# Windowed cross-attention followed by a top-2 mixture-of-experts feed-forward layer

A Trainium2 kernel in raw Bass, and a series of changes to it. Each change is traced through the code, then its result is given.

The kernel handles four blocks of 512 tokens. `schedule()` makes one list, `steps`, that every engine walks in the same order, each running only the branches that name its work: the tensor engine makes scores, products and transposes in PSUM banks, the scalar and vector engines empty them, and the sync engine issues DMAs. The bank `PM` is shared by many small jobs: the tensor engine increments `pm_full` after each use, and the engine that empties the bank increments `pm_free`. Expert weights pass through the eight slots of `WRAW`, where the vector engine scans each chunk for its largest magnitude, so that the weights can be scaled by powers of two and split into pairs of fp16 values. After attention, tokens are sent to expert regions in DRAM, processed in 39 tiles, scattered back and summed into the output.

## The inputs

The reference program's inputs, by name, type and shape:

~~~text
x: float32 [4, 512, 256]
ctx_1024: float32 [4, 512, 256]
g_xattn: float32 [1]
g_ffn: float32 [1]
L0_xattn_W_proj: float32 [256, 256]
L0_xattn_b_proj: float32 [256]
L0_ffn_Wg: float32 [8, 256]
L0_ffn_W1: float32 [8, 512, 256]
L0_ffn_W2: float32 [8, 512, 256]
L0_ffn_W3: float32 [8, 256, 512]
~~~

## The kernel

This version passes the check below. Parts that the changes do not touch are left out, as marked.

~~~python
from contextlib import ExitStack
import numpy as np
import concourse.bass as bass
from concourse import mybir
F32 = mybir.dt.float32
BF16 = mybir.dt.bfloat16
F16 = mybir.dt.float16
U32 = mybir.dt.uint32
I32 = mybir.dt.int32
ALU = mybir.AluOpType
ACT = mybir.ActivationFunctionType
AX = mybir.AxisListType
P = 128
B, T, D = 4, 512, 256
H, HD, WINDOW = 16, 16, 64
E, FI, TOPK = 8, 512, 2
NTOK = B * T
TPB = T // P
NT = NTOK // P
DB, FB = D // P, FI // P
EPS = 1e-5
Q_SCALE = 1.0 / HD ** 0.5
QUAD = 32
BAND = QUAD + 2 * WINDOW
PARTS = 6 * HD
ROWS = PARTS + 3
GROUP = 4
NG = H // GROUP
SLOTS_OF = (((0, 1, 2), (3, 5), (4,)), ((2, 3, 4), (1, 5), (0,)))
NEG = -1e30
REGION = NTOK + P
NTILES = NTOK * TOPK // P + E - 1
SPARE = E - 1
ROW = D + 2
CHUNK = DB * FI
NCHUNKS = 3 * E
STAGES = (0, 1, 2, 0, 1, 2, 0, 1, 3, 4, 5, 6, 2, 0, 1, 3)
def stage_of(i):
    n = i - E
    before = [m for m in range(n) if STAGES[m] == STAGES[n]]
    return STAGES[n], len(before) + 1, before[-1] + E if before else (E - 1 if STAGES[n] == 2 else None)
X_SCALE = 2.0 ** 11
SPLIT_ORDER = ([(0, e) for e in range(E)] + [(w, e) for w in (1, 2) for e in range(E // 2)] +
               [(w, e) for w in (1, 2) for e in range(E // 2, E)])
SLOTS = TOPK * NTOK
C_ID, C_MS, C_MT = 0, P, P + 3 * BAND
C_UP = C_MT + 2 * P
C_ONE = C_UP + P
NCB = C_ONE + P
C_IOTA, C_REG = NCB, NCB + E
C_TILE = C_REG + E
C_DEST = C_TILE + NTILES
C_P = C_DEST + NT
NCF = C_P + 1
SHEADS = [(0, 3), (3, 3), (6, 3), (9, 3), (12, 2), (14, 2)]
NS = len(SHEADS)
P_BUFS = 3
PAIR = 2
# ... lines 59 to 76 left out
    c[:, C_ONE:C_ONE + P] = 1.0
    c[:, C_IOTA:C_IOTA + E] = np.arange(E)
    c[:, C_REG:C_REG + E] = np.arange(E) * REGION
    c[:, C_TILE:C_TILE + NTILES] = np.arange(NTILES)
    c[:, C_DEST:C_DEST + NT] = TOPK * (np.arange(NT)[None, :] * P + p[:, None])
    c[:, C_P] = p
    pad = np.zeros((E + SPARE, P, ROW), np.float32)
    pad[:, :, D] = SLOTS + np.arange(E + SPARE)[:, None] * P + p[None, :]
    return c, pad
SCAN_UNIT = ((6, 7, 8, 9, 10, 11, 12, 13), (0, 1, 1, 2, 2, 3, 3, 4), (0, 1, 1, 2, 2, 3, 3, 4))
LOAD_UNIT = ((6, 7, 8, 9, 10, 11, 12, 13), (6, 7, 8, 9, 10, 11, 12, 13))
PREPARE = {2: ["ln1"], 3: ["xn"], 4: ["qturn"], 13: ["kpart1"], 14: ["ksplit", "qpart1"], 15: ["qsplit"]}
def prepare(b, names):
    made = {"kpart1": ("part1", b, 0), "ksplit": ("split", b, 0), "qpart1": ("part1", b, 1), "qsplit": ("split", b, 1)}
    return [made.get(name, (name, b)) for name in names]
def schedule():
    steps = [("ln1", 0), ("part1", 0, 0), ("split", 0, 0), ("stack", 0, 0), ("xn", 0), ("vcopy", 0), ("qturn", 0),
             ("part1", 0, 1), ("split", 0, 1), ("stack", 0, 1), ("ln1", 1), ("xn", 1)]
    between = {2: [("part1", 1, 0)], 6: [("split", 1, 0), ("stack", 1, 0), ("vcopy", 1)],
               10: [("qturn", 1), ("part1", 1, 1)], 13: [("split", 1, 1), ("stack", 1, 1)]}
    for u in range(NS * TPB):
        steps += [("smax", 0, u)] + between.get(u, [])
    steps += [("mrow", 0), ("mturn", 0)]
    splits = 0
    for b in range(B):
        first, last = (1, 12) if b == 0 else (5, 13)
        taken = 0
        for v in range(4 * NG):
            due = taken
            if b + 1 < B and first <= v:
                due = min(NS * TPB, -(-NS * TPB * (v + 1 - first) // (last - first)))
            banks = [("smax", b + 1, u) for u in range(taken, due)]
            taken = due
            steps.append(("score", b, v, 0))
            if b == B - 1 and splits:
                steps.append(("wlow", splits - 1))
            steps += banks[0:1]
            steps.append(("score", b, v, 1))
            steps += banks[1:2]
            if v >= 1:
                steps.append(("pv", b, v - 1))
                if v % 4 == 0:
                    steps.append(("yout", b, v // 4 - 1))
                if v % 4 == 1 and v > 1:
                    steps.append(("yturn", b, v // 4 - 1))
                    steps.append(("ynorm", b, v // 4 - 1))
# ... lines 123 to 126 left out
            if b > 0:
                steps += post(b - 1, v)
            if 2 <= b + 1 < B and v == 0:
                steps += [("stack", b + 1, 0), ("stack", b + 1, 1), ("vcopy", b + 1)]
            if b + 1 < B and v == last - 1:
                steps.append(("mrow", b + 1))
            if b + 1 < B and v == last:
                steps.append(("mturn", b + 1))
            if b < B - 1:
                steps += [("wscan", E * b + e) for e in range(E) if SCAN_UNIT[b][e] == v]
                if b < B - 2:
                    steps += [("wload", E * (b + 1) + e) for e in range(E) if LOAD_UNIT[b][e] == v]
                if b == B - 2:
                    steps += {15: [("wpower",)]}.get(v, [])
            else:
                steps += {0: [("wturn",)], 1: [("wcast",)]}.get(v, [])
                if v >= 2:
                    steps.append(("whigh", splits))
                    splits += 1
            if b + 2 < B:
                steps += prepare(b + 2, PREPARE.get(v, []))
    steps.append(("pv", B - 1, 4 * NG - 1))
    steps.append(("yout", B - 1, NG - 1))
    b = B - 1
    highs, lows = iter(range(splits, NCHUNKS)), iter(range(splits - 1, NCHUNKS))
    last = [("yturn", b, NG - 1), "high", ("ynorm", b, NG - 1), ("pturn", b, 0), ("pturn", b, 1), "high", "low", "low",
            ("proj", b, 0), "high", "low", ("proj", b, 1), ("ln2", b), "high", "low", ("xn2", b), "high", ("gturn", b, 0),
            ("gturn", b, 1), "high", "low", ("gate", b, 0), ("gate", b, 1), ("top2", b, 0), ("rank", b, 0),
            ("gates", b, 0), "high", "low", ("top2", b, 1), ("rank", b, 1), ("gates", b, 1), ("send", b, 0),
            ("send", b, 1), ("table",)]
    for step in last:
        steps.append(("whigh", next(highs)) if step == "high" else ("wlow", next(lows)) if step == "low" else step)
    steps += [("whigh", i) for i in highs] + [("wlow", i) for i in lows]
    return steps
def routed(b, part):
    if b == B - 1:
        return TPB // 2 * part, TPB // 2 * (part + 1), b + part
    return 0, TPB, b
def post(b, v):
    steps = [[], [("yturn", b, NG - 1), ("ynorm", b, NG - 1)], [("pturn", b, 0)], [("proj", b, 0), ("pturn", b, 1)],
             [("proj", b, 1)], [("ln2", b)], [("xn2", b)], [("gturn", b, 0)], [("gate", b, 0)], [("gturn", b, 1)],
             [("gate", b, 1)], [("top2", b, 0)], [("rank", b, 0), ("gates", b, 0), ("send", b, 0)]]
    return steps[v] if v < len(steps) else []
def build(nc, x, ctx_in, ctx_t, g_xattn, g_ffn, wp, bp, wg, w1, w2, w3, cst, pad, ones, out, xs, yt):
# ... lines 171 to 175 left out
    with ExitStack() as stack:
        def sb(name, shape, dt=F32):
            return stack.enter_context(nc.sbuf_tensor(name, shape, dt))
        def bank(name, n=1):
            return stack.enter_context(nc.psum_tensor(name, [P, 512 * n], F32))
        def sem(name):
            return stack.enter_context(nc.semaphore(name))
        CF, CB = sb("CF", [P, NCF]), sb("CB", [P, NCB], BF16)
        X = sb("X", [P, NT, D])
        C = sb("C", [P, 2, TPB, D])
        VA = sb("VA", [P, 2, TPB, H, 2 * HD])
        XN = sb("XN", [P, TPB, DB, HD, H // DB])
        PART = sb("PART", [P, 2, 3, DB, T], BF16)
        RES = sb("RES", [P, DB, T])
        QS = sb("QS", [P, 2, H, T], BF16)
        KS = sb("KS", [P, 2, H, T], BF16)
        PR = sb("PR", [P, P_BUFS, GROUP, 2 * P])
        W1S = sb("W1S", [P, 1 + E, CHUNK])
        CT = W1S[:, 0, :].rearrange("p (b t) -> p b t", b=DB)
        WRAW = W1S[:, 1:1 + E, :]
        WP, WG, BT = sb("WP", [P, DB, D]), sb("WG", [P, DB, E]), sb("BT", [P, D])
        YS = sb("YS", [P, T])
        YN = sb("YN", [P, TPB, D])
        YR = sb("YR", [P, TPB, GROUP])
        TS = sb("TS", [P, 2, DB, P])
        XR = sb("XR", [P, TPB, TOPK, ROW])
        XRH = [XR[:, :, k, 0:D].bitcast(F16) for k in range(TOPK)]
# ... lines 203 to 205 left out
        VE, RS, HALF = sb("VE", [P, 2, TPB]), sb("RS", [P, B, TPB]), sb("HALF", [P, TPB])
        VE2, RS2 = sb("VE2", [P, TPB]), sb("RS2", [P, TPB])
        GT = sb("GT", [P, 2])
        TG = sb("TG", [P, 2])
        MX, MR = sb("MX", [P, 2, TPB, H]), sb("MR", [P, TPB, H])
        MS = sb("MS", [P, TPB, 3, H], BF16)
        MT = sb("MT", [3 * H, 2, T], BF16)
        SC = sb("SC", [P, TPB, E])
        M8, I8 = sb("M8", [P, TPB, 8]), sb("I8", [P, TPB, 8], U32)
        IDF = sb("IDF", [P, TPB, TOPK])
        OH = sb("OH", [P, TOPK, TPB, E])
        PICK = sb("PICK", [P, TPB, E])
        AB, AC = sb("AB", [P, TPB, E], BF16), sb("AC", [P, TPB + 1, E], BF16)
        DF = sb("DF", [P, TPB])
        EX = sb("EX", [P, TPB])
        G2 = sb("G2", [P, TPB, TOPK])
        SLOT, HIT = sb("SLOT", [P, TPB, E]), sb("HIT", [P, TPB, E])
        POSF, POS = sb("POSF", [P, TPB, TOPK]), sb("POS", [P, TPB, TOPK], U32)
        MXW, MW = sb("MXW", [P, 3, E]), sb("MW", [P, 3])
        WE = sb("WE", [P, 3], I32)
        EM, DG = sb("EM", [3, 1]), sb("DG", [3, 3])
        WE2 = sb("WE2", [P, 3])
        UP = sb("UP", [P, 3], I32)
        DOWN = sb("DOWN", [P, 3])
        IDH = sb("IDH", [P, P], F16)
        PPOS = sb("PPOS", [1, E], I32)
        CNT, TIL, END = sb("CNT", [P, E]), sb("TIL", [P, E], I32), sb("END", [P, E])
        TILF, ONE8 = sb("TILF", [P, E]), sb("ONE8", [P, E])
        PAST, BEF = sb("PAST", [1, NTILES, E]), sb("BEF", [1, NTILES, E])
        TE, TB, TR = sb("TE", [1, NTILES]), sb("TB", [1, NTILES]), sb("TR", [1, NTILES])
        TX = sb("TX", [1, 2, NTILES], I32)
        DI = sb("DI", [P, 4], U32)
        WF = [W1S[:, :, :].rearrange("p e i -> p (e i)").bitcast(F16),
# ... lines 239 to 241 left out
        STAGE = [C[:, 0, :, :].rearrange("p t d -> p (t d)"), C[:, 1, :, :].rearrange("p t d -> p (t d)"),
                 W1S[:, E, :]] + [arena[:, CHUNK * i:CHUNK * (i + 1)] for i in range(4)]
        SIL = arena[:, 0:2 * FI].rearrange("p (n i) -> p n i", n=2)
        HS = arena[:, 2 * FI:4 * FI].rearrange("p (n i) -> p n i", n=2)
        HH = arena[:, 4 * FI:6 * FI].bitcast(F16).rearrange("p (n s i) -> p n s i", n=2, s=2)
        HT = arena[:, 6 * FI:8 * FI].bitcast(F16).rearrange("p (n s b t) -> p n s b t", n=2, s=2, b=FB)
        arena2 = PR[:, :, :, :].rearrange("p a h t -> p (a h t)")
        XI = arena2[:, 0:4 * ROW].rearrange("p (n r) -> p n r", n=4)
        YO = arena2[:, 4 * ROW:4 * ROW + 4 * D].rearrange("p (n d) -> p n d", n=4)
        XT = arena2[:, 4 * ROW + 4 * D:4 * ROW + 6 * D].bitcast(F16).rearrange("p (n s b t) -> p n s b t", n=2, s=2, b=DB)
        PAD = PART[:, :, :, :, :].rearrange("p s n b t -> p (s n b t)").bitcast(F32)[:, 0:E * ROW].rearrange(
            "p (e r) -> p e r", e=E)
        YC = W1S[:, 0:NT * TOPK * D // CHUNK, :].rearrange("p e i -> p (e i)").rearrange("p (t k d) -> p t k d", t=NT, k=TOPK)
        PT = [bank("PT0"), bank("PT1")]
        PS = [bank("PS0"), bank("PS1")]
        PK = [bank("PK0"), bank("PK1")]
        PY = bank("PY")
        PM = bank("PM")
        tail = {("pturn", B - 1, 0): PT[0], ("pturn", B - 1, 1): PT[1], ("proj", B - 1, 0): PS[0],
                ("proj", B - 1, 1): PS[1], ("gturn", B - 1, 0): PK[0], ("gturn", B - 1, 1): PK[1],
                ("gate", B - 1, 0): PM, ("gate", B - 1, 1): PY,
                ("rank", B - 1, 0): PT[0], ("rank", B - 1, 1): PT[1]}
        for half in range(2):
            tail["pturn", B - 2, half] = tail["gturn", B - 2, half] = PT[half]
            tail["proj", B - 2, half] = tail["gate", B - 2, half] = PS[half]
        tail_ts = [TS, RES[:, :, :].rearrange("p b t -> p (b t)")[:, 0:2 * D].rearrange(
            "p (t b q) -> p t b q", t=2, b=DB)]
        def bank_of(step):
            return tail.get(step, PM)
        def ts_of(step):
            return tail_ts[step[2]] if step in tail else TS
        P1, P2 = [PT[0], PS[0]], [PT[1], PS[1]]
        PHT, PXT, PYO = PK, PM, PY
        const_in = sem("const_in")
# ... lines 276 to 315 left out
        def raw(i):
            w, e = SPLIT_ORDER[i]
            return WRAW[:, e, :] if w == 0 else STAGE[stage_of(i)[0]]
        def keys_of(t, j):
            lo = P * t + QUAD * j - WINDOW
            return max(0, -lo), min(BAND, T - lo), lo
        def queries_of(kt):
            lo, hi = max(0, P * kt - WINDOW), min(T, P * kt + P + WINDOW)
            return lo, hi, lo - (P * kt - WINDOW)
        @block.sync
        def _(sp):
            def pad_rows():
                sp.wait_ge(pad_in, 16)
                sp.wait_ge(ends_ready, 1)
                for e in range(E):
                    row = sp.value_load(PPOS[0:1, e:e + 1], min_val=e * REGION, max_val=e * REGION + NTOK)
                    sp.dma_start(xs[bass.ds(row, P), :], PAD[:, e, :]).then_inc(spare_out, 16)
            sp.dma_start(X[:, 0:TPB, :], x[0:T, :].rearrange("(t p) d -> p t d", p=P)).then_inc(x_in[0], 16)
            sp.dma_start(CT[:, :, :], ctx_t[:, :, 0:T]).then_inc(ct_in[0], 16)
            sp.dma_start(CF[:, :], cst[:, :]).then_inc(const_in, 16)
            sp.dma_start(C[:, 0, :, :], ctx_in[0:T, :].rearrange("(t p) d -> p t d", p=P)).then_inc(ctx_in_ready[0], 16)
            sp.dma_start(KS[PARTS:ROWS, :, :, :].rearrange("p a h t -> p (a h t)").bitcast(I32), ones
                         ).then_inc(ones_in, 16)
            sp.dma_start(GT[:, 0:1], g_xattn.partition_broadcast(P)).then_inc(small_in, 16)
            sp.dma_start(GT[:, 1:2], g_ffn.partition_broadcast(P)).then_inc(small_in, 16)
            sp.dma_start(BT[:, :], bp.partition_broadcast(P)).then_inc(small_in, 16)
            for step in steps:
                if step[0] == "wload":
                    i = step[1]
                    sp.wait_ge(w_scanned, i - E + 1)
                    sp.dma_start(WRAW[:, i % E], (w2, w3, w1)[i // E][:, i % E].rearrange(
                        "p b i -> p (b i)")).then_inc(w_raw_in[i % E], 16)
                elif step[0] == "wturn":
                    for side in range(2):
                        sp.wait_ge(stack_in[side], 96 * B)
                    sp.dma_start(PAD[:, :, :], pad[0:E].rearrange("e p r -> p e r")).then_inc(pad_in, 16)
                elif step[0] == "whigh":
                    i = step[1]
                    w, e = SPLIT_ORDER[i]
# ... lines 355 to 363 left out
                    sp.dma_start(STAGE[stage], (w1, w2, w3)[w][:, e].rearrange(
                        "p b i -> p (b i)")).then_inc(stage_in[stage], 16)
                if step[0] == "split" and step[2] == 0 and step[1] + 1 < B:
                    b = step[1]
                    sp.wait_ge(parts_ready[0], 2 * b + 1)
# ... lines 369 to 393 left out
                elif step[0] == "mturn":
                    b = step[1]
                    sp.wait_ge(pm_free, pm_use[step])
                    if b >= 2:
                        sp.wait_ge(k_ready, 32 * (b - 1))
# ... lines 399 to 412 left out
            def load(j, r):
                row = sp.value_load(TX[0:1, 0, bass.ds(j, 1)], min_val=0, max_val=(E * REGION + (SPARE - 1) * P))
                sp.dma_start(XI[:, r, :], xs[bass.ds(row, P), :]).then_inc(xi_in[r], 16)
            def reload(j, r):
                sp.wait_ge(f_dest, j - 3)
                sp.wait_ge(f_yo, j - 3)
                load(j, r)
# ... lines 420 to 436 left out
            def chain(ins):
                done[0] += 1
                ins.then_inc(pool_step, 1)
                pool.wait_ge(pool_step, done[0])
# ... lines 441 to 485 left out
            def scatter(j, r):
                pool.wait_ge(f_dest, j + 1)
                pool.wait_ge(f_yo, j + 1)
                pool.sem_inc(tile_admitted, 1)
                pool.indirect_dma_start(yt[:, :], bass.IndirectOffsetOnAxis(DI[:, r:r + 1], 0),
                                        YO[:, r, :], None).then_inc(f_sent[r], 16)
            with pool.Fori(0, NTILES // 4) as i:
                for r in range(4):
                    scatter(4 * i + r, r)
            for r in range(NTILES % 4):
                scatter(NTILES // 4 * 4 + r, r)
        @block.scalar
        def _(act):
            for step in steps:
                kind = step[0]
                if kind in ("pturn", "gturn") and step[1] < B - 2:
                    act.wait_ge(pm_full, pm_use[step])
                    nc.scalar.activation(TS[:, :, :, :], PM[:, :].rearrange("p (t b q) -> p t b q", t=2, b=DB),
                                         ACT.Copy).then_inc(pm_free, 1)
                if kind == "part1":
                    b, side = step[1:]
                    if b:
                        act.wait_ge(stack_in[side], 96 * b)
                    if side == 0:
                        act.wait_ge(ct_in[b], 16)
                        nc.scalar.activation(PART[:, 0, 0, :, :], CT[:, :, :], ACT.Copy).then_inc(part1_ready[0], 1)
                    else:
                        act.wait_ge(q_turned, 4 * (b + 1))
                        for blk in range(DB):
                            last = nc.scalar.activation(PART[:, 1, 0, blk, :], PT[blk][:, :], ACT.Copy)
                        last.then_inc(part1_ready[1], 1)
                    if (b, side) == (0, 0):
                        act.wait_ge(small_in, 16 * 3)
                        nc.scalar.activation(TG[:, :], GT[:, :], ACT.Tanh).then_inc(tanh_done, 1)
                elif kind == "score":
# ... lines 521 to 524 left out
                    if n >= P_BUFS and pair == 0:
                        act.wait_ge(pv_done, n - P_BUFS + 1)
                    act.wait_ge(k_ready, 2 * n + pair + 1)
                    nc.scalar.activation(
                        PR[:, n % P_BUFS, 2 * pair:2 * pair + 2, 0:w],
                        PK[pair][:, 0:2 * w].rearrange("p (h q) -> p h q", h=2),
                        ACT.Exp).then_inc(exp_ready, 1)
                elif kind == "yout":
                    b, g = step[1:]
                    act.wait_ge(pv_done, 16 * b + 4 * g + 4)
                    if b + g > 0:
                        before = 4 * b + g - 1
                        act.wait_ge(pm_free, pm_use["yturn", before // NG, before % NG])
                    nc.scalar.activation(YS[:, :], PY[:, :], ACT.Copy).then_inc(y_out, 1)
                elif kind == "gturn":
                    b, k = step[1:]
                    act.wait_ge(xn2_ready, 4 * (b + 1))
                    nc.scalar.activation(XRH[k][:, :, 0:D], XN2, ACT.Copy, scale=X_SCALE).then_inc(xhigh_ready, 1)
                elif kind == "whigh":
                    i = step[1]
                    w, e = SPLIT_ORDER[i]
                    if i == 0:
                        act.wait_ge(scales_ready, 1)
                    if i == E:
                        act.wait_ge(k_ready, 32 * (B - 1))
                    if i == 2 * E:
                        act.wait_ge(k_ready, 32 * B)
                    if w == 0:
                        if i >= 1:
                            act.wait_ge(w_low, i)
                    else:
                        act.wait_ge(stage_in[stage_of(i)[0]], 16 * stage_of(i)[1])
                    nc.scalar.activation(WF[w][:, 2 * CHUNK * e:2 * CHUNK * e + CHUNK], raw(i), ACT.Copy,
                                         scale=UP[:, w:w + 1].bitcast(F32)).then_inc(w_high, 1)
                elif kind == "top2":
                    t0, t1, n = routed(*step[1:])
                    act.wait_ge(diff_ready, n + 1)
                    nc.scalar.activation(EX[:, t0:t1], DF[:, t0:t1], ACT.Exp).then_inc(ediff_ready, 1)
            def turn_x(j, r):
                act.wait_ge(f_xt, j + 1)
                nc.scalar.activation(XT[:, r % 2, :, :, :], PXT[:, 0:D].bitcast(F16).rearrange(
                    "p (s b t) -> p s b t", s=2, b=DB), ACT.Copy).then_inc(f_xts, 1)
            def silu(j, r):
                act.wait_ge(f_h1, j + 1)
                nc.scalar.activation(SIL[:, r % 2, :], P1[r % 2][:, :], ACT.Silu, scale=DOWN[:, 0:1]).then_inc(f_sil, 1)
            def high(j, r, again=True):
                act.wait_ge(f_hs, j + 1)
                if again:
                    act.wait_ge(f_ht, j - 1)
                nc.scalar.activation(HH[:, r % 2, 0, :], HS[:, r % 2, :], ACT.Copy).then_inc(f_high, 1)
            turn_x(0, 0)
            turn_x(1, 1)
# ... lines 577 to 594 left out
            for g in range(NT // PAIR):
                act.wait_ge(sum_ready, g + 1)
                act.dma_start(out[g * PAIR * P:(g + 1) * PAIR * P, :].rearrange("(t p) d -> p t d", p=P),
                              X[:, PAIR * g:PAIR * (g + 1), :]).then_inc(out_done, 16)
        @block.vector
        def _(dve):
            done = [0]
            use = [0]
            def chain(ins):
                done[0] += 1
                ins.then_inc(dve_step, 1)
                dve.wait_ge(dve_step, done[0])
            def pm_used():
                use[0] += 1
                dve.wait_ge(pm_full, use[0])
            def table():
                nc.vector.tensor_tensor(PPOS[:, :], CNT[0:1, :], CF[0:1, C_REG:C_REG + E], ALU.add).then_inc(ends_ready, 1)
# ... lines 612 to 628 left out
            for step in steps:
# ... lines 630 to 691 left out
                elif kind == "mturn":
                    b = step[1]
                    pm_used()
                    if b >= 2:
                        dve.wait_ge(mrow_in[b % 2], 16)
                    nc.vector.tensor_copy(MT[:, b % 2, :], PM[0:3 * H, 0:T // 2].bitcast(BF16)
                                          ).then_inc(pm_free, 1)
                elif kind == "ynorm":
                    b, g = step[1:]
                    pm_used()
                    y = PM[:, :].rearrange("p (t h c) -> p t h c", t=TPB, h=GROUP)
                    chain(nc.vector.reciprocal(YR[:, :, :], y[:, :, :, HD]))
                    nc.vector.tensor_tensor(
                        YN[:, :, g * 64:(g + 1) * 64].rearrange("p t (h c) -> p t h c", h=GROUP),
                        y[:, :, :, 0:HD], YR[:, :, :].unsqueeze(3).to_broadcast([P, TPB, GROUP, HD]),
                        ALU.mult).then_inc(pm_free, 1)
                elif kind in ("pturn", "gturn") and step[1] < B - 2:
                    use[0] += 1
                elif kind in ("pturn", "gturn"):
                    pm_used()
                    nc.vector.tensor_copy(ts_of(step)[:, :, :, :], bank_of(step)[:, :].rearrange("p (t b q) -> p t b q", t=2, b=DB)
                                          ).then_inc(pm_free, 1)
                elif kind == "proj":
                    b, half = step[1:]
                    i = 4 * b + 2 * half
                    pm_used()
                    nc.vector.scalar_tensor_tensor(
                        out=X[:, i:i + 2, :], in0=bank_of(step)[:, :].rearrange("p (t d) -> p t d", t=2), scalar=TG[:, 0:1],
                        in1=X[:, i:i + 2, :], op0=ALU.mult, op1=ALU.add).then_inc(pm_free, 1)
                    dve.wait_ge(pm_free, use[0])
                elif kind == "ln2":
                    b = step[1]
# ... lines 724 to 739 left out
                elif kind == "wscan":
                    i = step[1]
                    dve.wait_ge(w_raw_in[i % E], 16 * (i // E + 1))
                    nc.vector.tensor_reduce(MXW[:, (i // E + 1) % 3, i % E:i % E + 1], WRAW[:, i % E], AX.X, ALU.max,
                                            apply_absolute_value=True).then_inc(w_scanned, 1)
                elif kind == "wpower":
                    dve.wait_ge(w_scanned, NCHUNKS)
                    chain(nc.vector.tensor_reduce(MW[:, :], MXW[:, :, :], AX.X, ALU.max))
                    chain(nc.vector.tensor_scalar(MW[:, :], MW[:, :], 2.0 ** -30, None, ALU.max))
                    nc.vector.tensor_scalar(WE[:, :], MW[:, :].bitcast(I32), 0x7F800000, None,
                                            ALU.bitwise_and).then_inc(w_power, 1)
                elif kind == "wturn":
                    pm_used()
                    nc.vector.tensor_reduce(EM[:, :], PM[0:3, 0:P], AX.X, ALU.max).then_inc(pm_free, 1)
                    dve.wait_ge(pm_free, use[0])
                    nc.vector.tensor_scalar(DG[:, :], CF[0:3, C_ID:C_ID + 3], EM[:, 0:1], None,
                                            ALU.mult).then_inc(em_ready, 1)
                elif kind == "wcast":
                    pm_used()
                    nc.vector.tensor_copy(WE2[:, :], PM[:, 0:3]).then_inc(pm_free, 1)
                    dve.wait_ge(pm_free, use[0])
                    chain(nc.vector.tensor_scalar(UP[:, :], WE2[:, :].bitcast(I32), -1.0,
                                                  float((2 * 127 + 14) << 23), ALU.mult, ALU.add))
# ... lines 763 to 779 left out
                elif kind == "gate":
# ... lines 781 to 787 left out
                    nc.vector.tensor_copy(SC[:, 2 * half:2 * half + 2, :],
                                          bank_of(step)[:, 0:2 * E].rearrange("p (t e) -> p t e", t=2)).then_inc(pm_free, 1)
                    dve.wait_ge(pm_free, use[0])
                elif kind == "top2":
                    b = step[1]
# ... lines 793 to 833 left out
                elif kind == "rank":
# ... lines 835 to 841 left out
                    nc.vector.tensor_tensor(SLOT[:, t0:t1, :], bank_[:, 0:nt * E].rearrange("p (t e) -> p t e", t=nt),
                                            reg, ALU.add).then_inc(pm_free, 1)
                    dve.wait_ge(pm_free, use[0])
                    for k in range(TOPK):
                        chain(nc.vector.tensor_tensor(HIT[:, t0:t1, :], OH[:, k, t0:t1, :], SLOT[:, t0:t1, :], ALU.mult))
# ... lines 847 to 850 left out
            def product(j, r, again=True):
                dve.wait_ge(f_sil, j + 1)
                dve.wait_ge(f_h2, j + 1)
                if again:
                    dve.wait_ge(f_low, j - 1)
                nc.vector.scalar_tensor_tensor(out=HS[:, r % 2, :], in0=P2[r % 2][:, :], scalar=DOWN[:, 1:2],
                                               in1=SIL[:, r % 2, :], op0=ALU.mult, op1=ALU.mult).then_inc(f_hs, 1)
                dve.wait_ge(f_high, j + 1)
                nc.vector.tensor_tensor(HH[:, r % 2, 1, :], HS[:, r % 2, :], HH[:, r % 2, 0, :],
                                        ALU.subtract).then_inc(f_low, 1)
            def turn_h(j, r):
                dve.wait_ge(f_ht, j + 1)
                nc.vector.tensor_copy(HT[:, r % 2, :, :, :], PHT[r % 2][:, :].bitcast(F16).rearrange(
                    "p (s b t) -> p s b t", s=2, b=FB)).then_inc(f_hts, 1)
            def gated(j, r):
                dve.wait_ge(xi_in[r], xin(j, r))
                nc.vector.tensor_copy(DI[:, r:r + 1], XI[:, r, D:D + 1]).then_inc(f_dest, 1)
                dve.wait_ge(f_y, j + 1)
                nc.vector.tensor_scalar(YO[:, r, :], PYO[:, 0:D], XI[:, r, D + 1:D + 2], DOWN[:, 2:3],
                                        ALU.mult, ALU.mult).then_inc(f_yo, 1)
            def xin(j, r):
                return 4 * (j - r) + 16
            def step_of(j, r, wait_sent, again=True):
                turn_h(j, r)
                product(j + 1, r + 1, again)
                if wait_sent:
                    dve.wait_ge(f_sent[r % 4], 4 * (j - r % 4))
                gated(j, r % 4)
# ... lines 879 to 888 left out
            dve.wait_ge(f_sent[j % 4], 4 * (j - j % 4))
            gated(j, j % 4)
            for g in range(NT // PAIR):
                dve.wait_ge(yc_in[g], 16)
                xt, yk = X[:, PAIR * g:PAIR * (g + 1), :], YC[:, PAIR * g:PAIR * (g + 1), :, :]
                chain(nc.vector.tensor_tensor(xt, xt, yk[:, :, 0, :], ALU.add))
                nc.vector.tensor_tensor(xt, xt, yk[:, :, 1, :], ALU.add).then_inc(sum_ready, 1)
        @block.tensor
        def _(pe):
            use, last_use = [0], [0]
            def pm_take():
                if last_use[0]:
                    pe.wait_ge(pm_free, last_use[0])
                use[0] += 1
                last_use[0] = use[0]
            def keep_warm(n):
                for _ in range(n):
                    nc.tensor.matmul(PY[:, :], ident_b, CB[:, 0:512], start=True, stop=True)
            pe.wait_ge(const_in, 16)
            for step in steps:
                kind = step[0]
                if kind == "qturn":
                    b = step[1]
                    if b:
                        pe.wait_ge(parts_ready[1], 2 * b - 1)
                    for t in range(TPB):
                        pe.wait_ge(xn_ready, 4 * b + t + 1)
                        for blk in range(DB):
                            last = nc.tensor.transpose(PT[blk][:, t * P:(t + 1) * P],
                                                       XN[:, t, blk, :, :].rearrange("p c h -> p (c h)"), ident)
                        last.then_inc(q_turned, 1)
# ... lines 920 to 950 left out
                elif kind == "mturn":
# ... lines 952 to 954 left out
                    for t in range(TPB):
                        last = nc.tensor.transpose(PM[0:3 * H, 64 * t:64 * (t + 1)].bitcast(BF16),
                                                   MS[:, t, :, :].rearrange("p a h -> p (a h)"), ident_b)
                    last.then_inc(pm_full, 1)
                elif kind == "wturn":
                    pe.wait_ge(w_power, 1)
                    pm_take()
                    nc.tensor.transpose(PM[0:3, 0:P], WE[:, :].bitcast(F32), ident).then_inc(pm_full, 1)
                elif kind == "wcast":
                    pe.wait_ge(em_ready, 1)
                    pm_take()
                    nc.tensor.matmul(PM[:, 0:3], CF[0:3, C_ONE:C_ONE + P], DG[:, :], start=True,
                                     stop=True).then_inc(pm_full, 1)
                elif kind == "score":
                    b, v, pair = step[1:]
# ... lines 970 to 988 left out
                elif kind == "pv":
# ... lines 990 to 993 left out
                    if v == 0:
                        pe.wait_ge(v_ready, b + 1)
                        if b == 0:
                            pe.wait_ge(setup_done, 4)
                    if kt == 0 and n > 0:
                        pe.wait_ge(y_out, 4 * b + g)
                    for h in range(GROUP):
# ... lines 1001 to 1005 left out
                elif kind == "yturn":
                    b, g = step[1:]
                    pe.wait_ge(y_out, 4 * b + g + 1)
                    pm_take()
                    for t in range(TPB):
                        last = nc.tensor.transpose(PM[:, P * t:P * (t + 1)], YS[:, P * t:P * (t + 1)], ident)
                    last.then_inc(pm_full, 1)
                elif kind in ("pturn", "gturn"):
                    b, half = step[1:]
                    if kind == "pturn":
                        pe.wait_ge(pm_free, pm_use["yturn", b, NG - 1])
                    elif b == B - 1:
                        pe.wait_ge(xn2_ready, 4 * b + 2 * half + 2)
                    else:
                        pe.wait_ge(xn2_ready, 4 * (b + 1))
                    if step in tail:
                        use[0] += 1
                    else:
                        pm_take()
                    for t in range(2):
                        src = YN[:, 2 * half + t, :] if kind == "pturn" else XN2[:, 2 * half + t, :]
                        for blk in range(DB):
                            c = (t * DB + blk) * P
                            last = nc.tensor.transpose(bank_of(step)[:, c:c + P], src[:, blk * P:(blk + 1) * P], ident)
                    last.then_inc(pm_full, 1)
                elif kind in ("proj", "gate"):
                    if step in (("proj", 0, 0), ("gate", 0, 0)):
                        pe.wait_ge(w_in, 32)
                    if step in tail:
                        use[0] += 1
                        turn = ("pturn" if kind == "proj" else "gturn", step[1], step[2])
                        pe.wait_ge(pm_free, pm_use[turn])
                    else:
                        pm_take()
                    w, n = (WP, D) if kind == "proj" else (WG, E)
                    for t in range(2):
                        for blk in range(DB):
                            last = nc.tensor.matmul(bank_of(step)[:, t * n:(t + 1) * n], ts_of(step)[:, t, blk, :], w[:, blk, :],
                                                    start=(blk == 0), stop=(blk == DB - 1))
                    last.then_inc(pm_full, 1)
                elif kind == "rank":
                    t0, t1, before = routed(*step[1:])
# ... lines 1048 to 1059 left out
                    nc.tensor.matmul(bank_[:, n:n + E], CB[:, C_ONE:C_ONE + P], AC[:, t1, :],
                                     start=False, stop=True, skip_group_check=True).then_inc(pm_full, 1)
            def turn_x(j, r):
                pe.wait_ge(xi_in[r % 4], 4 * (j - r % 4) + 16)
                xi = XI[:, r % 4, 0:D].bitcast(F16)
                for blk in range(2 * DB):
                    last = nc.tensor.transpose(PXT[:, 0:D].bitcast(F16)[:, blk * P:(blk + 1) * P],
                                               xi[:, blk * P:(blk + 1) * P], IDH[:, :])
                last.then_inc(f_xt, 1)
            def expert(j):
                return pe.value_load(TX[0:1, 1, bass.ds(j, 1)], min_val=0, max_val=E - 1)
            def products(bank_, turned, blocks, w, e, n, done):
                pairs = [(blk, s, t) for blk in range(blocks) for s, t in ((0, 0), (0, 1), (1, 0))]
                for i, (blk, s, t) in enumerate(pairs):
                    last = nc.tensor.matmul(bank_[:, 0:n], turned[:, s, blk, :],
                                            WF[w][:, bass.ds(e * (2 * CHUNK) + t * CHUNK + blk * n, n)],
                                            start=(i == 0), stop=(i == len(pairs) - 1))
                last.then_inc(done, 1)
            def hidden(w, bank_, e, r, done):
                products(bank_, XT[:, r % 2], DB, w, e, FI, done)
            def turn_h(j, r):
                pe.wait_ge(f_low, j + 1)
                for s in range(2):
                    for blk in range(FB):
                        at = (s * FB + blk) * P
                        last = nc.tensor.transpose(PHT[r % 2][:, :].bitcast(F16)[:, at:at + P],
                                                   HH[:, r % 2, s, blk * P:(blk + 1) * P], IDH[:, :])
                last.then_inc(f_ht, 1)
            def outputs(j, r, e):
                pe.wait_ge(f_hts, j + 1)
                pe.wait_ge(f_yo, j)
                products(PYO, HT[:, r % 2], FB, 2, e, D, f_y)
            pe.wait_ge(pm_free, use[0])
            pe.wait_ge(cb_ready, 2)
            pe.wait_ge(table_ready, 1)
# ... lines 1095 to 1098 left out
            turn_x(1, 1)
            pe.wait_ge(w_low, NCHUNKS)
            e0 = expert(0)
            hidden(0, P1[0], e0, 0, f_h1)
            hidden(1, P2[0], e0, 0, f_h2)
            def steady(j, r, turn=True):
                e_next = expert(j + 1)
                pe.wait_ge(f_xts, j + 2)
                hidden(0, P1[(r + 1) % 2], e_next, r + 1, f_h1)
                turn_h(j, r)
                if turn:
                    turn_x(j + 2, r + 2)
                hidden(1, P2[(r + 1) % 2], e_next, r + 1, f_h2)
                outputs(j, r, expert(j))
# ... lines 1113 to 1123 left out
_OUT = (B, T, D)
def kernel(**inputs):
# ... lines 1126 to 1128 left out
    def rows(w, blocks):
        w = np.swapaxes(w, -1, -2)
        w = w.reshape(*w.shape[:-2], blocks, P, w.shape[-1])
        return np.ascontiguousarray(np.moveaxis(w, -2, 0))
# ... lines 1133 to 1151 left out
    args = {k: nc.dram_tensor(k, v.shape, mybir.dt.from_np(v.dtype), kind="ExternalInput").ap()
            for k, v in arrays.items()}
    out = nc.dram_tensor("out", (NTOK, D), F32, kind="ExternalOutput").ap()
    xs = nc.dram_tensor("xs", (E * REGION + SPARE * P, ROW), F32, kind="Internal").ap()
    yt = nc.dram_tensor("yt", (SLOTS + (E + SPARE) * P, D), F32, kind="Internal").ap()
# ... lines 1157 to 1160 left out
~~~

## The check

Each version is built for the chip and then run in the instruction-level simulator with its race detector on. The run must end, and the outputs must be finite and agree with the reference within bounds. A version can fail by a data race (a PSUM bank conflict among them), a semaphore race, a deadlock, NaN or inf, wrong values, a read of memory that it has not written, or a refusal by the build. The simulator fills memory that was never written with NaN and refuses most reads of bytes that still belong to an earlier tile.

## Change 1, to the kernel above

~~~diff
--- before.py
+++ after.py
@@ -83,8 +83,7 @@
     pad = np.zeros((E + SPARE, P, ROW), np.float32)
     pad[:, :, D] = SLOTS + np.arange(E + SPARE)[:, None] * P + p[None, :]
     return c, pad
-SCAN_UNIT = ((6, 7, 8, 9, 10, 11, 12, 13), (0, 1, 1, 2, 2, 3, 3, 4), (0, 1, 1, 2, 2, 3, 3, 4))
-LOAD_UNIT = ((6, 7, 8, 9, 10, 11, 12, 13), (6, 7, 8, 9, 10, 11, 12, 13))
+SCAN_UNIT = (6, 7, 8, 9, 10, 14, 15, 15)
 PREPARE = {2: ["ln1"], 3: ["xn"], 4: ["qturn"], 13: ["kpart1"], 14: ["ksplit", "qpart1"], 15: ["qsplit"]}
 def prepare(b, names):
     made = {"kpart1": ("part1", b, 0), "ksplit": ("split", b, 0), "qpart1": ("part1", b, 1), "qsplit": ("split", b, 1)}
@@ -133,9 +132,7 @@
             if b + 1 < B and v == last:
                 steps.append(("mturn", b + 1))
             if b < B - 1:
-                steps += [("wscan", E * b + e) for e in range(E) if SCAN_UNIT[b][e] == v]
-                if b < B - 2:
-                    steps += [("wload", E * (b + 1) + e) for e in range(E) if LOAD_UNIT[b][e] == v]
+                steps += [("wscan", E * b + e) for e in range(E) if SCAN_UNIT[e] == v]
                 if b == B - 2:
                     steps += {15: [("wpower",)]}.get(v, [])
             else:
@@ -261,9 +258,6 @@
                 ("proj", B - 1, 1): PS[1], ("gturn", B - 1, 0): PK[0], ("gturn", B - 1, 1): PK[1],
                 ("gate", B - 1, 0): PM, ("gate", B - 1, 1): PY,
                 ("rank", B - 1, 0): PT[0], ("rank", B - 1, 1): PT[1]}
-        for half in range(2):
-            tail["pturn", B - 2, half] = tail["gturn", B - 2, half] = PT[half]
-            tail["proj", B - 2, half] = tail["gate", B - 2, half] = PS[half]
         tail_ts = [TS, RES[:, :, :].rearrange("p b t -> p (b t)")[:, 0:2 * D].rearrange(
             "p (t b q) -> p t b q", t=2, b=DB)]
         def bank_of(step):
@@ -340,9 +334,9 @@
             sp.dma_start(GT[:, 1:2], g_ffn.partition_broadcast(P)).then_inc(small_in, 16)
             sp.dma_start(BT[:, :], bp.partition_broadcast(P)).then_inc(small_in, 16)
             for step in steps:
-                if step[0] == "wload":
-                    i = step[1]
-                    sp.wait_ge(w_scanned, i - E + 1)
+                if step[0] == "wscan" and step[1] + E < NCHUNKS:
+                    i = step[1] + E
+                    sp.wait_ge(w_scanned, step[1] + 1)
                     sp.dma_start(WRAW[:, i % E], (w2, w3, w1)[i // E][:, i % E].rearrange(
                         "p b i -> p (b i)")).then_inc(w_raw_in[i % E], 16)
                 elif step[0] == "wturn":
@@ -705,8 +699,6 @@
                         YN[:, :, g * 64:(g + 1) * 64].rearrange("p t (h c) -> p t h c", h=GROUP),
                         y[:, :, :, 0:HD], YR[:, :, :].unsqueeze(3).to_broadcast([P, TPB, GROUP, HD]),
                         ALU.mult).then_inc(pm_free, 1)
-                elif kind in ("pturn", "gturn") and step[1] < B - 2:
-                    use[0] += 1
                 elif kind in ("pturn", "gturn"):
                     pm_used()
                     nc.vector.tensor_copy(ts_of(step)[:, :, :, :], bank_of(step)[:, :].rearrange("p (t b q) -> p t b q", t=2, b=DB)
@@ -895,12 +887,11 @@
                 nc.vector.tensor_tensor(xt, xt, yk[:, :, 1, :], ALU.add).then_inc(sum_ready, 1)
         @block.tensor
         def _(pe):
-            use, last_use = [0], [0]
+            use = [0]
             def pm_take():
-                if last_use[0]:
-                    pe.wait_ge(pm_free, last_use[0])
+                if use[0]:
+                    pe.wait_ge(pm_free, use[0])
                 use[0] += 1
-                last_use[0] = use[0]
             def keep_warm(n):
                 for _ in range(n):
                     nc.tensor.matmul(PY[:, :], ident_b, CB[:, 0:512], start=True, stop=True)
@@ -1014,7 +1005,7 @@
                     b, half = step[1:]
                     if kind == "pturn":
                         pe.wait_ge(pm_free, pm_use["yturn", b, NG - 1])
-                    elif b == B - 1:
+                    elif step in tail:
                         pe.wait_ge(xn2_ready, 4 * b + 2 * half + 2)
                     else:
                         pe.wait_ge(xn2_ready, 4 * (b + 1))
~~~

The change moves the loads of later weight chunks to the `wscan` steps of blocks 0 and 1, retimes the scans, has the vector engine copy `pturn` and `gturn` for every block, and drops the `B - 2` entries from `tail`. Two things are to be checked: whether each use of `PM` is evacuated and counted in `pm_free` exactly once across engines, and whether every `wscan` stands ahead of `wpower` in the vector stream.

The scalar stream keeps `if kind in ("pturn", "gturn") and step[1] < B - 2:`, which waits with `act.wait_ge(pm_full, pm_use[step])`, copies `PM` into `TS` and increments `pm_free`. The vector stream has lost its counting branch, so for blocks 0 and 1 it calls `pm_used()` and runs its own `tensor_copy`. These steps are not in `tail`, so `bank_of(step)` is `PM` and `ts_of(step)` is `TS`.

At `pturn` of block 0, half 0, the tensor engine's one `pm_full` increment releases both engines. No line puts either read behind the other, and both cover 128 partitions of one bank. The Trainium skill's page "PSUM — Partial Sum Buffer" counts reads by two engines on one bank and quadrant as a collision. A second fault is two `pm_free` increments for one use; it needs a finished copy, so the unordered reads come first.

`SCAN_UNIT` ends with 15, 15. The `wscan` list is appended before `wpower` at unit 15, so all 24 scans precede it. The scans hold; the bank is raced.

Verdict: it fails with a data race.

Result: the version failed with a data race.

~~~text
PsumBankConflict: PSUM bank conflict (core 0): Activation READ(PM) and the earlier DVE READ(PM) both use PSUM bank 7, partitions 0-31, and nothing orders them: the earlier instruction is DVE instruction #141 and engine Activation is only synchronized with DVE instructions through #140. Two engines may not access one 2048-byte PSUM bank within the same 32-partition quadrant at the same time, reads included and whether or not their bytes overlap (here partitions 0-127 on DVE and 0-127 on Activation): the bank is one single-ported RAM per partition and the hardware does not arbitrate. On trn2 the NEFF runs to completion and NRT reports TRAINIUM_NC_ERROR_TYPE_PSUM_COLLISION (NRT_EXEC_COMPLETED_WITH_ERR, code 1004), a colliding read can return corrupted data and a colliding Activation or DVE write is mostly dropped; measured for every pairing of a PE write, an Activation read or write and a DVE read or write in one block, clean across quadrants and across banks. Order the two with a semaphore wait, or put them on different banks. (neuron-cc's scheduler fences such pairs, in a pass concourse does not run; Tile serializes the accesses to each PSUM bank.)
[cut]
~~~

## Change 2, to the kernel above

~~~diff
--- before.py
+++ after.py
@@ -498,10 +498,6 @@
         def _(act):
             for step in steps:
                 kind = step[0]
-                if kind in ("pturn", "gturn") and step[1] < B - 2:
-                    act.wait_ge(pm_full, pm_use[step])
-                    nc.scalar.activation(TS[:, :, :, :], PM[:, :].rearrange("p (t b q) -> p t b q", t=2, b=DB),
-                                         ACT.Copy).then_inc(pm_free, 1)
                 if kind == "part1":
                     b, side = step[1:]
                     if b:
~~~

The change removes the scalar engine's copy of `PM` into `TS` at the `pturn` and `gturn` steps of blocks below `B - 2`. Two things are to be checked: whether the vector engine's `use` count still matches `pm_full` at those steps, and whether some engine still fills `TS` and increments `pm_free` for each of them.

At `pturn` and `gturn` of blocks 0 and 1 the vector engine runs only `use[0] += 1`. The tensor engine still ends each with `last.then_inc(pm_full, 1)`. Six uses of `PM` come before `pturn` of block 0, half 0: `mturn` of blocks 0 and 1, and four `yturn` of block 0. That `pturn` is use 7 and `proj` of half 0 is use 8, so the vector count still agrees with `pm_full`.

The removed lines were the only copy of `PM` into `TS` for those steps and the only `pm_free` increment. The vector engine frees uses 1 to 6, so `pm_free` stands at 6. For `proj` the tensor engine calls `pm_take()`, where `last_use[0]` is 7, and waits for `pm_free` to reach 7.

The vector engine has passed `pturn` without incrementing and waits in `proj` for `pm_full` to reach 8; it is 7. Increment 8 comes from the matmuls behind the tensor engine's wait, and the next `pm_free` increment comes from the vector instruction behind its own wait. The circle is closed before the unfilled `TS` is read.

Verdict: it deadlocks.

Result: the version deadlocked.

~~~text
DeadlockException: Deadlock detected!
simulate(): machine quiescent with 24 timeline(s) still parked — deadlock:
  Core 0: DVE waits for PE, PE waits for DVE.
  The program has branches, so an instruction said to be still to come may never run.
  Core 0: DVE is stuck at I-1629 (TensorScalarPtr, kernel.py:714): pm_full (Sem148) is 7 and must be >= 8. PE I-3525 (Matmult, kernel.py:1039) would add 1, but comes 3 instructions after I-3522, where PE is stuck; 51 more instructions would add to it.
  Core 0: PE is stuck at I-3522 (Matmult, kernel.py:1039): pm_free (Sem149) is 6 and must be >= 7. DVE I-1629 (TensorScalarPtr, kernel.py:714) would add 1, but DVE is stuck at it; 44 more instructions would add to it.
  Core 0: SP is stuck a
~~~

## Change 3, to the kernel above

~~~diff
--- before.py
+++ after.py
@@ -83,8 +83,7 @@
     pad = np.zeros((E + SPARE, P, ROW), np.float32)
     pad[:, :, D] = SLOTS + np.arange(E + SPARE)[:, None] * P + p[None, :]
     return c, pad
-SCAN_UNIT = ((6, 7, 8, 9, 10, 11, 12, 13), (0, 1, 1, 2, 2, 3, 3, 4), (0, 1, 1, 2, 2, 3, 3, 4))
-LOAD_UNIT = ((6, 7, 8, 9, 10, 11, 12, 13), (6, 7, 8, 9, 10, 11, 12, 13))
+SCAN_UNIT = (6, 7, 8, 9, 10, 11, 12, 13)
 PREPARE = {2: ["ln1"], 3: ["xn"], 4: ["qturn"], 13: ["kpart1"], 14: ["ksplit", "qpart1"], 15: ["qsplit"]}
 def prepare(b, names):
     made = {"kpart1": ("part1", b, 0), "ksplit": ("split", b, 0), "qpart1": ("part1", b, 1), "qsplit": ("split", b, 1)}
@@ -133,11 +132,9 @@
             if b + 1 < B and v == last:
                 steps.append(("mturn", b + 1))
             if b < B - 1:
-                steps += [("wscan", E * b + e) for e in range(E) if SCAN_UNIT[b][e] == v]
-                if b < B - 2:
-                    steps += [("wload", E * (b + 1) + e) for e in range(E) if LOAD_UNIT[b][e] == v]
+                steps += [("wscan", E * b + e) for e in range(E) if SCAN_UNIT[e] == v]
                 if b == B - 2:
-                    steps += {15: [("wpower",)]}.get(v, [])
+                    steps += {14: [("wpower",)]}.get(v, [])
             else:
                 steps += {0: [("wturn",)], 1: [("wcast",)]}.get(v, [])
                 if v >= 2:
@@ -261,9 +258,6 @@
                 ("proj", B - 1, 1): PS[1], ("gturn", B - 1, 0): PK[0], ("gturn", B - 1, 1): PK[1],
                 ("gate", B - 1, 0): PM, ("gate", B - 1, 1): PY,
                 ("rank", B - 1, 0): PT[0], ("rank", B - 1, 1): PT[1]}
-        for half in range(2):
-            tail["pturn", B - 2, half] = tail["gturn", B - 2, half] = PT[half]
-            tail["proj", B - 2, half] = tail["gate", B - 2, half] = PS[half]
         tail_ts = [TS, RES[:, :, :].rearrange("p b t -> p (b t)")[:, 0:2 * D].rearrange(
             "p (t b q) -> p t b q", t=2, b=DB)]
         def bank_of(step):
@@ -340,9 +334,9 @@
             sp.dma_start(GT[:, 1:2], g_ffn.partition_broadcast(P)).then_inc(small_in, 16)
             sp.dma_start(BT[:, :], bp.partition_broadcast(P)).then_inc(small_in, 16)
             for step in steps:
-                if step[0] == "wload":
-                    i = step[1]
-                    sp.wait_ge(w_scanned, i - E + 1)
+                if step[0] == "wscan" and step[1] + E < NCHUNKS:
+                    i = step[1] + E
+                    sp.wait_ge(w_scanned, step[1] + 1)
                     sp.dma_start(WRAW[:, i % E], (w2, w3, w1)[i // E][:, i % E].rearrange(
                         "p b i -> p (b i)")).then_inc(w_raw_in[i % E], 16)
                 elif step[0] == "wturn":
@@ -498,10 +492,6 @@
         def _(act):
             for step in steps:
                 kind = step[0]
-                if kind in ("pturn", "gturn") and step[1] < B - 2:
-                    act.wait_ge(pm_full, pm_use[step])
-                    nc.scalar.activation(TS[:, :, :, :], PM[:, :].rearrange("p (t b q) -> p t b q", t=2, b=DB),
-                                         ACT.Copy).then_inc(pm_free, 1)
                 if kind == "part1":
                     b, side = step[1:]
                     if b:
@@ -705,8 +695,6 @@
                         YN[:, :, g * 64:(g + 1) * 64].rearrange("p t (h c) -> p t h c", h=GROUP),
                         y[:, :, :, 0:HD], YR[:, :, :].unsqueeze(3).to_broadcast([P, TPB, GROUP, HD]),
                         ALU.mult).then_inc(pm_free, 1)
-                elif kind in ("pturn", "gturn") and step[1] < B - 2:
-                    use[0] += 1
                 elif kind in ("pturn", "gturn"):
                     pm_used()
                     nc.vector.tensor_copy(ts_of(step)[:, :, :, :], bank_of(step)[:, :].rearrange("p (t b q) -> p t b q", t=2, b=DB)
@@ -895,12 +883,11 @@
                 nc.vector.tensor_tensor(xt, xt, yk[:, :, 1, :], ALU.add).then_inc(sum_ready, 1)
         @block.tensor
         def _(pe):
-            use, last_use = [0], [0]
+            use = [0]
             def pm_take():
-                if last_use[0]:
-                    pe.wait_ge(pm_free, last_use[0])
+                if use[0]:
+                    pe.wait_ge(pm_free, use[0])
                 use[0] += 1
-                last_use[0] = use[0]
             def keep_warm(n):
                 for _ in range(n):
                     nc.tensor.matmul(PY[:, :], ident_b, CB[:, 0:512], start=True, stop=True)
@@ -1014,7 +1001,7 @@
                     b, half = step[1:]
                     if kind == "pturn":
                         pe.wait_ge(pm_free, pm_use["yturn", b, NG - 1])
-                    elif b == B - 1:
+                    elif step in tail:
                         pe.wait_ge(xn2_ready, 4 * b + 2 * half + 2)
                     else:
                         pe.wait_ge(xn2_ready, 4 * (b + 1))
~~~

The change issues weight loads at `wscan` steps on one scan timetable, moves `wpower` a unit earlier, drops the `B - 2` entries from `tail`, and gives every `pturn` and `gturn` copy to the vector engine. Two things are to be checked: whether each `PM` use gets exactly one evacuation and one `pm_free` increment in order, and whether all scans precede `wpower` in the vector stream.

The scalar copy and the vector engine's counting branch go together. Every `pturn` and `gturn` now meets one `pm_used()`, one `tensor_copy` and one `pm_free` increment, all in the vector stream. `mturn`, `ynorm`, `proj`, `gate`, `rank`, `wturn` and `wcast` are also freed there, once each. Block 2, gone from `tail`, falls back to `PM` and `TS`, and `pm_take()` waits for `pm_free` to reach `use[0]`, which is every earlier use. Only `tail` steps, all of block 3, skip `pm_take()`, and that block's last `yturn` stands ahead of them, so no `pm_take()` follows them. Each use has one reader and one increment, in order.

`SCAN_UNIT` runs from 6 to 13, one scan a unit, and `wpower` stands at unit 14 of block 2. Three blocks of eight give 24 scans, equal to `NCHUNKS`, all earlier in the stream. Loads keep pace: the sync engine waits for `w_scanned` to reach `step[1] + 1` before refilling that slot, and the next scan of the slot waits on `w_raw_in` for 16 more.

Verdict: it passes the check.

Result: the version passed the check.

## Change 4, on top of change 3

~~~diff
--- before.py
+++ after.py
@@ -83,7 +83,7 @@
     pad = np.zeros((E + SPARE, P, ROW), np.float32)
     pad[:, :, D] = SLOTS + np.arange(E + SPARE)[:, None] * P + p[None, :]
     return c, pad
-SCAN_UNIT = (6, 7, 8, 9, 10, 11, 12, 13)
+SCAN_UNIT = (4, 6, 8, 10, 12, 13, 14, 15)
 PREPARE = {2: ["ln1"], 3: ["xn"], 4: ["qturn"], 13: ["kpart1"], 14: ["ksplit", "qpart1"], 15: ["qsplit"]}
 def prepare(b, names):
     made = {"kpart1": ("part1", b, 0), "ksplit": ("split", b, 0), "qpart1": ("part1", b, 1), "qsplit": ("split", b, 1)}
~~~

The change respaces the units at which the eight `wscan` steps of each block are placed, starting at unit 4 and ending at unit 15. Two things are to be checked: whether every `wscan` that `wpower` waits for through `w_scanned` comes before it in the vector stream, and whether each `WRAW` slot is reloaded only after its earlier chunk has been scanned.

`wpower` begins with `dve.wait_ge(w_scanned, NCHUNKS)`, and `NCHUNKS = 3 * E` is 24. Each `wscan` adds one, and blocks 0, 1 and 2 have eight each. Blocks 0 and 1 bring the count to 16. In block 2, units 4, 6, 8, 10, 12, 13 and 14 hold the scans of experts 0 to 6, so the count is 23 when unit 14's scan is done. The version it starts from places `{14: [("wpower",)]}`, appended straight after that unit's scans. Expert 7, chunk 23, is at unit 15.

The vector engine therefore stops at 23, waiting for 24, and the one scan that would add the last increment lies behind that wait in the same stream. The circle holds a single engine, and everything needing later vector work stops with it.

For the slots, the sync engine waits for `w_scanned` to reach `step[1] + 1` before loading chunk `step[1] + E` into `WRAW[:, i % E]`. The units ascend, so the count names the chunk, and no slot is refilled before its scan. That place holds; the vector stream is stuck.

Verdict: it deadlocks.

Result: the version deadlocked.

~~~text
DeadlockException: Deadlock detected!
simulate(): machine quiescent with 21 timeline(s) still parked — deadlock:
  core 0 I-1117: parked on SemWait { wait: SyncWait { sync_type: semaphore, id: 144, ant_name: Some("k_ready"), wait_mode: sem_ge_imm, wait_value: Some(99), wait_reg: None }, receive_overhead_ns: 8 }
  core 0 I-1119: parked on DeviceAcquire { device: Engine { engine: Activation, component: WAIT_STAGE }, role: OTHER, parts: DeviceParts { mask: 65535, mode: 0 } }
  core 0 I-1121: parked on DeviceAcquire { device: Engine { engine: Activation, component: WAIT_STAGE }, role: OTHER, parts: DeviceParts { mask: 65535, mode: 0 } }
  core 0 I-1997: parked on SemWait { wait: SyncWait { sync_type: semaphore, id: 173, ant_name: Some("w_scanned"), wait_mode: sem_ge_imm, wait_value: Some(24), wait_reg: None }, receive_overhead_ns: 7 }
[cut]
~~~

## Change 5, to the kernel above

~~~diff
--- before.py
+++ after.py
@@ -83,8 +83,7 @@
     pad = np.zeros((E + SPARE, P, ROW), np.float32)
     pad[:, :, D] = SLOTS + np.arange(E + SPARE)[:, None] * P + p[None, :]
     return c, pad
-SCAN_UNIT = ((6, 7, 8, 9, 10, 11, 12, 13), (0, 1, 1, 2, 2, 3, 3, 4), (0, 1, 1, 2, 2, 3, 3, 4))
-LOAD_UNIT = ((6, 7, 8, 9, 10, 11, 12, 13), (6, 7, 8, 9, 10, 11, 12, 13))
+SCAN_UNIT = (6, 7, 8, 9, 10, 11, 12, 13)
 PREPARE = {2: ["ln1"], 3: ["xn"], 4: ["qturn"], 13: ["kpart1"], 14: ["ksplit", "qpart1"], 15: ["qsplit"]}
 def prepare(b, names):
     made = {"kpart1": ("part1", b, 0), "ksplit": ("split", b, 0), "qpart1": ("part1", b, 1), "qsplit": ("split", b, 1)}
@@ -133,11 +132,9 @@
             if b + 1 < B and v == last:
                 steps.append(("mturn", b + 1))
             if b < B - 1:
-                steps += [("wscan", E * b + e) for e in range(E) if SCAN_UNIT[b][e] == v]
-                if b < B - 2:
-                    steps += [("wload", E * (b + 1) + e) for e in range(E) if LOAD_UNIT[b][e] == v]
+                steps += [("wscan", E * b + e) for e in range(E) if SCAN_UNIT[e] == v]
                 if b == B - 2:
-                    steps += {15: [("wpower",)]}.get(v, [])
+                    steps += {14: [("wpower",)]}.get(v, [])
             else:
                 steps += {0: [("wturn",)], 1: [("wcast",)]}.get(v, [])
                 if v >= 2:
@@ -340,9 +337,9 @@
             sp.dma_start(GT[:, 1:2], g_ffn.partition_broadcast(P)).then_inc(small_in, 16)
             sp.dma_start(BT[:, :], bp.partition_broadcast(P)).then_inc(small_in, 16)
             for step in steps:
-                if step[0] == "wload":
-                    i = step[1]
-                    sp.wait_ge(w_scanned, i - E + 1)
+                if step[0] == "wscan" and step[1] + E < NCHUNKS:
+                    i = step[1] + E
+                    sp.wait_ge(w_scanned, step[1] + 1)
                     sp.dma_start(WRAW[:, i % E], (w2, w3, w1)[i // E][:, i % E].rearrange(
                         "p b i -> p (b i)")).then_inc(w_raw_in[i % E], 16)
                 elif step[0] == "wturn":
~~~

The change replaces the per-block scan and load timetables by one `SCAN_UNIT`, issues each next weight load at the matching `wscan` step, and moves `wpower` from unit 15 to unit 14. Two things are to be checked: whether the sync engine's waits on `w_scanned` and the vector engine's on `w_raw_in` can always be met in stream order, and whether all `NCHUNKS` scans precede `wpower`.

At `wscan` i, for i below 16, the sync engine waits for `w_scanned` to reach i + 1 and loads chunk i + 8 into slot i % 8. The vector engine's scan i waits for `w_raw_in[i % E]` to reach `16 * (i // E + 1)`. For i of 8 or more, that load is issued at step `wscan` i − 8, a whole block earlier; the first eight loads are untouched. So load i needs scan i − 8 and scan i needs load i, a chain running only backwards through `steps`. The Trainium skill's page "PSUM — Partial Sum Buffer" gives the vector queue as strict FIFO with increments at completion, so count i + 1 means the slot has been read, and each `w_raw_in` semaphore has at most one reload outstanding.

`SCAN_UNIT` gives experts 0 to 7 the units 6 to 13 in each of blocks 0, 1 and 2. That makes 24 scans, equal to `NCHUNKS`, with chunk 23 at unit 13 of block 2. `wpower` stands at unit 14 of that block, so its wait is covered by scans already ahead of it.

Verdict: it passes the check.

Result: the version passed the check.

## Change 6, on top of change 3

~~~diff
--- before.py
+++ after.py
@@ -98,7 +98,7 @@
     steps += [("mrow", 0), ("mturn", 0)]
     splits = 0
     for b in range(B):
-        first, last = (1, 12) if b == 0 else (5, 13)
+        first, last = (1, 12) if b == 0 else (5, 14)
         taken = 0
         for v in range(4 * NG):
             due = taken
@@ -695,6 +695,8 @@
                         YN[:, :, g * 64:(g + 1) * 64].rearrange("p t (h c) -> p t h c", h=GROUP),
                         y[:, :, :, 0:HD], YR[:, :, :].unsqueeze(3).to_broadcast([P, TPB, GROUP, HD]),
                         ALU.mult).then_inc(pm_free, 1)
+                elif kind in ("pturn", "gturn") and step[1] < B - 2:
+                    use[0] += 1
                 elif kind in ("pturn", "gturn"):
                     pm_used()
                     nc.vector.tensor_copy(ts_of(step)[:, :, :, :], bank_of(step)[:, :].rearrange("p (t b q) -> p t b q", t=2, b=DB)
~~~

The change spreads the later blocks' `smax` steps over one more unit, so `mrow` and `mturn` move one unit later, and makes the vector engine only count `pturn` and `gturn` of blocks below `B - 2`. Two things are to be checked: whether `MT` is complete before the next block's scores need it, and whether those steps still get `TS` filled and `pm_free` incremented.

For blocks after 0, `first, last` is now 5, 14, and `NS * TPB` is 24. At unit 13 `due` is 24 · 9 / 9 = 24, so `smax` ends there; `mrow` is at unit 13 and `mturn`, which fills `MT[:, b % 2, :]`, at unit 14. The next block's first `score` is at its unit 0, later in `steps`. That order stands.

The new vector branch only runs `use[0] += 1` for `pturn` and `gturn` of blocks 0 and 1. In the version it starts from, the scalar stream has no branch for `pturn`, and its `gturn` branch writes `XRH`. So no engine fills `TS` or increments `pm_free` there.

`mturn` of blocks 0 and 1 and four `yturn` of block 0 are uses 1 to 6 of `PM`, all freed. `pturn` of block 0, half 0, is use 7 and raises `pm_full` to 7. For `proj`, use 8, `pm_take()` waits for `pm_free` to reach 7, but it is 6. The vector engine waits in `proj` for `pm_full` to reach 8, which only those blocked matmuls give. Each engine waits on the other.

Verdict: it deadlocks.

Result: the version deadlocked.

~~~text
DeadlockException: Deadlock detected!
simulate(): machine quiescent with 24 timeline(s) still parked — deadlock:
  Core 0: DVE waits for PE, PE waits for DVE.
  The program has branches, so an instruction said to be still to come may never run.
  Core 0: DVE is stuck at I-1619 (TensorScalarPtr, kernel.py:708): pm_full (Sem148) is 7 and must be >= 8. PE I-3525 (Matmult, kernel.py:1032) would add 1, but comes 3 instructions after I-3522, where PE is stuck; 51 more instructions would add to it.
  Core 0: PE is stuck at I-3522 (Matmult, kernel.py:1032): pm_free (Sem149) is 6 and must be >= 7. DVE I-1619 (TensorScalarPtr, kernel.py:708) would add 1, but DVE is stuck at it; 44 more instructions would add to it.
  Core 0: SP is stuck at
~~~
